# A change to a kernel

A Trainium2 kernel in Tile. Each change is traced through the code before it is run; then its result is given, and at the end why.

## The inputs

From the reference program:

~~~python
kernel_name = 'mk_seq_postln_d1_jaxref_r4_43dfb8'
~~~

The reference program's inputs, by name, type and shape:

~~~text
L0_attn_x: float32 [8, 1024, 256]
L0_attn_Wq: float32 [256, 1024]
L0_attn_bq: float32 [1024]
L0_attn_Wk: float32 [256, 1024]
L0_attn_bk: float32 [1024]
L0_attn_Wv: float32 [256, 1024]
L0_attn_bv: float32 [1024]
L0_attn_Wo: float32 [1024, 256]
L0_attn_bo: float32 [256]
L0_ffn_in_proj_w: float32 [768, 256]
L0_ffn_in_proj_b: float32 [768]
L0_ffn_out_proj_w: float32 [256, 256]
L0_ffn_out_proj_b: float32 [256]
L0_ffn_ln1_g: float32 [256]
L0_ffn_ln1_b: float32 [256]
L0_ffn_ln2_g: float32 [256]
L0_ffn_ln2_b: float32 [256]
L0_ffn_wg: float32 [256, 8]
L0_ffn_w1: float32 [8, 256, 1024]
L0_ffn_b1: float32 [8, 1024]
L0_ffn_w2: float32 [8, 1024, 256]
L0_ffn_b2: float32 [8, 256]
~~~

## The kernel

This version passes the check below. Parts that the changes do not touch are left out, as marked.

~~~python
from contextlib import ExitStack
import concourse.bass as bass
import concourse.tile as tile
from concourse import mybir
from concourse.masks import make_identity, make_upper_triangular
from concourse._compat import with_exitstack
FP = mybir.dt.float32
BF = mybir.dt.bfloat16
I32 = mybir.dt.int32
ET = mybir.EngineType
AF = mybir.ActivationFunctionType
ALU = mybir.AluOpType
AX = mybir.AxisListType
PSUM = bass.MemoryType.PSUM
P = 128
D = 256
DC = D // P
H1, C1 = 16, 64
HID = H1 * C1
L, N = 8, 1024
NT = L * N // P
NJ = N // P
E, FF = 8, 1024
FC = FF // P
CAP = L * N // E
PB = P // L
HW2 = 64
RW = 2 * D + 1
EARLY = 2
EPS = 1e-5
MASKED = 1e30
@with_exitstack
def fused_kernel(ctx: ExitStack, tc: tile.TileContext, a: dict, out: bass.AP):
    nc = tc.nc
    const = ctx.enter_context(tc.tile_pool(name="const", bufs=1))
    small = ctx.enter_context(tc.tile_pool(name="small", bufs=4))
    ident = const.tile([P, P], FP, name="ident")
    make_identity(nc, ident)
    mhalf = const.tile([P, 1], FP, name="mhalf")
    nc.gpsimd.memset(mhalf, -0.5)
    dram = ctx.enter_context(tc.tile_pool(name="dram", bufs=1, space=bass.MemoryType.DRAM))
    x1_d = dram.tile([L * N, D], FP, name="x1_d")
    lg_d = dram.tile([NJ, P, L, E], FP, name="lg_d")
    rows_d = dram.tile([L * N, RW], FP, name="rows_d")
    def norm_scalars(r, rs=None):
        st = small.tile([P, 6], FP, name="st")
        nc.vector.bn_stats(out=st, in_=r)
        mv = small.tile([P, 2], FP, name="mv")
        nc.vector.bn_aggr(out=mv, in_=st)
        ve = small.tile([P, 1], FP, name="ve")
        nc.gpsimd.tensor_scalar(ve, mv[:, 1:2], EPS, None, ALU.add)
        if rs is None:
            rs = small.tile([P, 1], FP, name="rs")
        nc.gpsimd.tensor_tensor(rs, ve, mhalf, ALU.pow)
        return mv[:, 0:1], rs
    both = ctx.enter_context(tc.tile_pool(name="both", bufs=1))
    share = {
        "wk": both.tile([P, DC, HID], FP, name="wk"),
        "wq": both.tile([P, DC, HID], FP, name="wq"),
        "wv": both.tile([P, DC, HID], FP, name="wv"),
        "bias": both.tile([P, 2, HID + 4 * E], FP, name="bias"),
        "V": both.tile([P, 2, H1, 4, 32], FP, name="V0"),
        "R": both.tile([P, 4, 8, C1], FP, name="R0"),
        "bqk": both.tile([P, 4], FP, name="bqk"),
        "in_b_v": both.tile([P, D + E], FP, name="row_in_b_v"),
        "wg": both.tile([P, DC, E], FP, name="wg"),
        "ww": both.tile([P, DC, 3, E], FP, name="ww"),
        "wrow": both.tile([P, 2, E], FP, name="wrow"),
        "mean": both.tile([P, E], FP, name="mean"),
        **{n: both.tile([P, DC], FP, name=f"col_{n}") for n in ("ln1_g", "ln1_b", "out_b")},
        "rep": both.tile([P, L, PB], BF, name="rep"),
        "other": both.tile([P, L, PB], BF, name="other"),
# ... lines 73 to 83 left out
    def matrix(t, axes):
        return t.rearrange(f"p {axes} -> p ({axes})")[:, : FC * D * (2 if axes == "j h u c" else 1)].rearrange("p (f d) -> p f d", d=D)
    V = matrix(share["V"], "j h u c")
# ... lines 87 to 92 left out
    late = ctx.enter_context(tc.tile_pool(name="late", bufs=1))
    keep = {
        "w12": late.tile([P, DC, E, D], FP, name="w12"),
        "acc": late.tile([P, E, D], FP, name="acc"),
        "hot": late.tile([P, E, NT], FP, name="hot"),
        "gain": late.tile([P, D], FP, name="gain"),
        "red": late.tile([P, NT], FP, name="red"),
# ... lines 100 to 104 left out
def constants(nc, late, keep):
    def new(name, shape):
        keep[name] = late.tile(shape, FP, name=name)
        return keep[name]
    def count(name, shape, pattern, base, step):
        nc.gpsimd.iota(
            new(name, shape), pattern=pattern, base=base, channel_multiplier=step, allow_small_or_imprecise_dtypes=True
        )
# ... lines 113 to 124 left out
def phase_a(tc, a, ident, x1_d, norm_scalars, share, view):
    nc = tc.nc
    G = 4
    NR = 4
    HT = 4
    TC = HT * C1
    T0 = (H1 - HT) // 2 * C1
    own = slice(T0, T0 + TC)
    levels = {"A": [(16, 0, 4)], "B": [(16, 4, 4)], "C": [(8, 0, 16)], "F": [(4, 0, 32), (2, 0, 64), (1, 0, 128), (0, 0, 256)]}
    inner = {1: (2, 3), 2: (0, 1)}
    chunk = [0, 1, 2, 5, 6, 7, 3, 4]
    slot = {c: s for s, c in enumerate(chunk)}
    with (
        tc.tile_pool(name="aw", bufs=1) as wp,
        tc.tile_pool(name="ax", bufs=2) as xp,
        tc.tile_pool(name="aone", bufs=1) as op,
        tc.tile_pool(name="atok", bufs=2) as tp,
        tc.tile_pool(name="apair", bufs=3, space=PSUM) as pq,
        tc.tile_pool(name="aps", bufs=1, space=PSUM) as pps,
        tc.manual_schedule(),
    ):
# ... lines 146 to 148 left out
        def load(t):
            xT = xp.tile([P, DC, P], FP, name="xT")
            nc.sync.dma_start(xT, xT_d[:, :, t * P : (t + 1) * P])
            xT_of[t] = xT
# ... lines 153 to 158 left out
        for i, n in enumerate(("k", "q")):
            bias[n] = share["bias"][:, i, :HID]
            nc.scalar.dma_start(bias[n], a[f"b{n}"].partition_broadcast(P))
        nc.vector.tensor_scalar(bias["q"], bias["q"], C1**-0.5, None, ALU.mult)
        bv = wp.tile([P, HID // P], FP, name="bv")
        bv_c = a["bv"].rearrange("(c p) -> p c", p=P)
        for to, of, n in ((0, 0, 3), (3, 5, 3), (6, 3, 2)):
            nc.scalar.dma_start(bv[:, to : to + n], bv_c[:, of : of + n], allow_slow_non_contiguous=True)
        wo = wp.tile([P, HID // P, D], FP, name="wo")
        nc.sync.dma_start(wo, a["Wo"].rearrange("(c p) d -> p c d", p=P))
        bo = wp.tile([P, D], FP, name="bo")
        nc.scalar.dma_start(bo, a["bo"].partition_broadcast(P))
        spare = [[wp.tile([P, 2, 512], FP, name=f"e{i}{j}") for j in range(2)] for i in range(3)]
        sel = wp.tile([P, 4, 32], BF, name="sel")
        late = wp.tile([P, 32], BF, name="late")
# ... lines 174 to 182 left out
        HH = HID // 2
        lim = {}
        for n, big in (("hi", 3e38), ("lo", -3e38)):
            lim[n] = wp.tile([P, HH], FP, name=f"lim_{n}")
            nc.vector.memset(lim[n], big)
            nc.vector.memset(lim[n].rearrange("p (h c) -> p h c", c=C1)[:, :, 0:1], -big)
        odd = wp.tile([P, 1], FP, name="odd")
        nc.vector.tensor_reduce(odd, ident.rearrange("p (t s) -> p s t", s=2)[:, 1, :], AX.X, ALU.add)
        minus = wp.tile([P, 4], FP, name="minus")
        nc.vector.tensor_reduce(
            minus, ident.rearrange("p (u a e) -> p a u e", u=4, a=4), AX.XY, ALU.add
        )
        nc.vector.tensor_scalar(minus, minus, odd, -1.0, ALU.mult, ALU.mult)
        NV = 2 * H1 - HT
        Rs, Ls, Vs = [], [], []
        for i in range(2):
            Ls.append(wp.tile([P, 16, 4, 32], FP, name=f"L{i}"))
            R = wp.tile([P, 4, 8, C1], FP, name=f"R{i}") if i else share["R"]
            nc.gpsimd.memset(R, 0.0)
            Rs.append(R)
            V = wp.tile([P, NV, 4, 32], FP, name=f"V{i}") if i else share["V"].rearrange("p j h u c -> p (j h) u c")[:, :NV]
# ... lines 204 to 207 left out
        def preset(i):
            nc.vector.tensor_copy(Ls[i], minus[:, None, :, None].to_broadcast([P, 16, 4, 32]))
        preset(0)
        event = wp.tile([1, 1], FP, name="event")
        wait = mybir.DependencyInfo(mybir.DependencyClass.Sync, mybir.DependencyReason.DATA)
        nd = wp.tile([P, 2, HID], FP, name="nd")
        Ss = [wp.tile([P, 4, 2 * G, C1], FP, name=f"S{i}") for i in range(2)]
        nc.gpsimd.memset(Ss[0][:, :, 2 * G - 2 :, 0:32], 0.0)
        nc.gpsimd.memset(Ss[1][:, :, :2, 0:32], 0.0)
        part = {w: wp.tile([P, 2, TC // 2], FP, name=f"part{w}") for w in (16, 8, 4, 2, 1)}
        corner = share["V"].rearrange("p j h u c -> p (j h u c)")[:, NV * P :].rearrange("p (s f) -> p s f", s=2)
        part[0] = corner
        state = {}
        def proj_k(t, half):
            if half == 0:
                state["k", t] = xp.tile([P, HID], FP, name="k")
            k = state["k", t]
            cols = slice(half * 512, half * 512 + 512)
            ps = pps.tile([P, 512], FP, name="ps")
            for c in range(DC):
                nc.tensor.matmul(ps, xT_of[t][:, c, :], w["k"][:, c, cols], start=c == 0, stop=c == DC - 1)
            nc.vector.tensor_tensor(k[:, cols], ps, bias["k"][:, cols], ALU.add)
        def proj_v(t, half):
            if half == 0:
                state["vT", t] = op.tile([P, HID // P, P], FP, name="vT")
            vT = state["vT", t]
            ps = pps.tile([P, 512], FP, name="ps")
# ... lines 235 to 250 left out
        def spread_v(t, ww, half):
            src = state["vT", t].rearrange("p i (w u a b) -> p i w u a b", w=2, u=4, a=4)
            for qd in (2 * half, 2 * half + 1):
                at, n = (H1, (H1 - HT) // 2) if qd % 2 else (0, H1 // 2)
                V = Vs[ww][:, at : at + 2 * n].rearrange("p (i r) u (a b) -> p i r u a b", r=2, a=4)
                for aa in range(4):
                    nc.vector.tensor_copy(
                        V[32 * aa : 32 * aa + 32, :, qd // 2, :, aa, 0:4],
                        src[32 * qd : 32 * qd + 32, :n, ww, :, aa, :],
                    )
        def proj_q(t, half):
            qm = state["qm", t]
            cols = slice(half * 512, half * 512 + 512)
            ps = pps.tile([P, 512], FP, name="ps")
            for c in range(DC):
                nc.tensor.matmul(ps, xT_of[t][:, c, :], w["q"][:, c, cols], start=c == 0, stop=c == DC - 1)
            nc.vector.scalar_tensor_tensor(
                qm[:, 0, cols], ps, C1**-0.5, bias["q"][:, cols], ALU.mult, ALU.add
            )
        def extrema(t, half):
            if half == 0:
                state["qm", t] = xp.tile([P, 2, HID], FP, name="qm")
            k = state["k", t]
            cols = slice(half * HH, half * HH + HH)
            hi = state["qm", t][:, 1, cols]
            nc.vector.tensor_tensor_scan(hi, lim["hi"], k[:, cols], 0.0, ALU.min, ALU.max)
            lo = op.tile([P, HH], FP, name="lo")
            state["scan", t, half] = nc.vector.tensor_tensor_scan(lo, lim["lo"], k[:, cols], 0.0, ALU.max, ALU.min)
            state["lo", t, half] = lo
        def products(t, half):
            qm = state["qm", t]
            cols = slice(half * HH, half * HH + HH)
            hi, lo = qm[:, 1, cols], state["lo", t, half]
            nc.gpsimd.tensor_tensor(hi, hi, qm[:, 0, cols], ALU.mult)
            nc.gpsimd.tensor_tensor(lo, lo, qm[:, 0, cols], ALU.mult)
        def maxima(t, half):
            hi, lo = state["qm", t][:, 1, half * HH : half * HH + HH], state["lo", t, half]
            nc.vector.tensor_tensor(hi, hi, lo, ALU.max)
        def build(t, r):
# ... lines 290 to 292 left out
            R = Rs[r % 2].rearrange("(x b s) c h i -> x b s c (h i)", b=4, s=2)
# ... lines 294 to 308 left out
        def gather(r):
            one = nc.gpsimd.memset(event, 0.0)
            for _, dma in state["moved"]:
                tc.add_manual_dep(one.ins, dma.ins.name, wait, reason="operands")
            state["ready", r % 2] = one, state["moved"]
        def scores(t, c, which):
            r = c // 2
            R, Lt = Rs[r % 2], Ls[r % 2]
            h0 = (c % 2) * G
            pair = [pq.tile([P, 2, 512], FP, name="pair") for _ in range(2)]
            bank = [pair[u // 2][:, u % 2, :] for u in range(4)]
            heads = range(2 * which, 2 * which + 2) if which < 2 else range(4)
            n = 64 if which < 2 else 32
            g = c % 4
            free = inner.get(g, ()) if which == 2 else ()
            at = 0 if which < 2 or 0 not in free else 256
            width = 256 if free else 512
            masked = [h for h in heads if h not in free]
            for x, h in sorted(enumerate(heads), key=lambda xh: xh[1] not in free):
                if h == masked[0]:
                    for u in range(4):
                        pr = slice(32 * u, 32 * u + 32)
                        nc.tensor.matmul(
                            bank[u][:, at : at + width].rearrange("p (n i) -> p n i", i=n)[:, :, 0:32],
                            sel[pr].rearrange("p a j -> p (a j)"),
                            late[pr, None, :].to_broadcast([32, width // n, 32]),
                            start=True,
                            stop=False,
                            skip_group_check=True,
                        )
                jb = 0 if which < 2 or h in free else 1
                for u in range(4):
                    pr = slice(32 * u, 32 * u + 32)
                    one = nc.tensor.matmul(
                        bank[u][:, x * 4 * n : (x + 1) * 4 * n].rearrange("p (b i) -> p b i", i=n),
                        Lt[pr, 2 * (h0 + h) + jb].rearrange("p a j -> p (a j)"),
                        R[pr, :, h0 + h, 64 - n :],
                        start=h in free,
                        stop=h in free or h == masked[-1],
                        skip_group_check=True,
                    )
                    ready, moved = state["ready", r % 2]
                    tc.add_manual_dep(one.ins, ready.ins.name, wait, reason="operands")
                    for part_, dma in moved:
                        if part_ is None or part_ == u:
                            tc.declare_no_dep(one.ins, dma.ins, reason="waited for by the event")
            es = spare.pop(0)
            for i in range(2):
                nc.scalar.activation(es[i], pair[i], AF.Exp)
            state["e", t, c, which] = es
        def sums(t, c, which):
            ww, g = divmod(c, 4)
            h0 = g * G
            ps = pps.tile([P, 512], FP, name="sum")
            alone = which == "inner"
            heads = inner[g] if alone else (2 * which, 2 * which + 1)
            e2 = state["e", t, c, 2]
            for x, h in enumerate(heads):
                hp = h0 + h
                v = 2 * slot[hp // 2] + hp % 2
                if alone:
                    dst = ps[:, x * P : (x + 1) * P].rearrange("p (b i) -> p b i", b=4)
                else:
                    dst = ps[:, x * 256 : (x + 1) * 256].rearrange("p (b i) -> p b i", b=4)
                    e = state["e", t, c, which]
                    for u in range(4):
                        nc.tensor.matmul(
                            dst[32 * u : 32 * u + 32],
                            Vs[ww][:, v, u, :],
                            e[u // 2][:, u % 2, x * 256 : (x + 1) * 256].rearrange("p (b i) -> p b i", b=4),
                            start=True,
                            stop=False,
                            skip_group_check=True,
                        )
                    dst = dst[:, :, 32:]
                for u in range(4):
                    nc.tensor.matmul(
                        dst[32 * u : 32 * u + 32],
                        Vs[ww][:, v if alone else H1 + v, u, :],
                        e2[u // 2][:, u % 2, h * P : (h + 1) * P].rearrange("p (b i) -> p b i", b=4),
                        start=alone,
                        stop=True,
                        skip_group_check=True,
                    )
            last = alone or which == 1 and g not in inner
            if not alone:
                spare.append(state.pop(("e", t, c, which)))
            if last:
                spare.append(state.pop(("e", t, c, 2)))
            S = Ss[g // 2]
            at = G * (g % 2) + heads[0]
            i0 = 32 if alone else 0
            nc.scalar.copy(
                S[:, :, at : at + 2, i0:].rearrange("p b h i -> p h b i"),
                ps[:, : 8 * (C1 - i0)].rearrange("p (h b i) -> p h b i", h=2, b=4),
            )
            if last and g % 2 == 1:
                tok = nd[64 * ww : 64 * ww + 64].rearrange("(x b) s f -> x b s f", b=4)
                Sx = S.rearrange("(x b) c h i -> x b c (h i)", b=8)
                for b in range(4):
                    for s in range(2):
                        nc.gpsimd.dma_start(
                            tok[:, b, s, (h0 - G) * C1 : (h0 + G) * C1], Sx[:, 4 if s else b, b, :]
                        )
        def token_v(t, ps):
            n = TC // P
            for i in range(n):
                nc.tensor.transpose(ps[:, (2 + i) * P : (3 + i) * P], state["vT", t][:, HID // P - n + i, :], ident)
            state["vt", t] = xp.tile([P, TC], FP, name="vt")
            state["pv", t] = ps
        def token_v_out(t):
            nc.scalar.copy(state["vt", t], state["pv", t][:, 2 * P : 2 * P + TC])
        def token_row(row, level, second):
            w, b, nb = level
            if w:
                return row.rearrange("p (b z i) -> p b z i", z=2, i=w)[:, b : b + nb, second, :]
            return row
        def token_tiles(t, n):
            tiles = []
            flat, at = None, 0
            for w, b, nb in levels[n]:
                if w > 1:
                    if flat is None:
                        size = sum(x * x * y for x, _, y in levels[n] if x > 1)
                        flat = (tp if n != "F" else op).tile([P, size], FP, name="s" if n != "F" else "s4")
# ... lines 434 to 440 left out
        def token_scores(t, n):
            token_tiles(t, n)
            for level, s in zip(levels[n], state["s", t, n][1]):
                w = level[0]
                k, q = token_row(state["k", t][:, own], level, 0), token_row(state["qm", t][:, 0, own], level, 1)
                if w > 1:
                    shape = [P, level[2], w, w]
                    k, q = k[:, :, None, :].to_broadcast(shape), q[:, :, :, None].to_broadcast(shape)
                nc.vector.tensor_tensor(s, k, q, ALU.mult)
        def token_less(t, n):
            for level, s in zip(levels[n], state["s", t, n][1]):
                w = level[0]
                m = token_row(state["qm", t][:, 1, own], level, 1)
                if w > 1:
                    m = m[:, :, :, None].to_broadcast([P, level[2], w, w])
                one = nc.gpsimd.tensor_tensor(s, s, m, ALU.subtract)
                if n == "A" and t + 1 < NT:
                    tc.add_manual_dep(one.ins, state["scan", t + 1, 0].ins.name, wait, reason="behind the scans")
        def token_exp(t, n):
            flat, tiles = state["s", t, n]
            nc.scalar.activation(flat, flat, AF.Exp)
            for level, s in zip(levels[n], tiles):
                if level[0] < 2:
                    nc.scalar.activation(s, s, AF.Exp)
        def token_weigh(t, n):
            for level, s in zip(levels[n], state["s", t, n][1]):
                w, b, nb = level
                v = token_row(state["vt", t], level, 0)
                if w < 2:
                    num = part[w][:, 0, :]
                    nc.vector.tensor_tensor(num[:, :, None] if w else num, s, v, ALU.mult)
                    continue
                nc.vector.tensor_reduce(token_place(level, 1), s, AX.X, ALU.add)
                nc.vector.tensor_tensor(s, s, v[:, :, None, :].to_broadcast([P, nb, w, w]), ALU.mult)
        def token_place(level, z):
            w, b, nb = level
            return part[w][:, z, :].rearrange("p (b i) -> p b i", i=w)[:, b : b + nb, :]
        def token_sums(t, n):
            for level, s in zip(levels[n], state["s", t, n][1]):
                if level[0] > 1:
                    nc.vector.tensor_reduce(token_place(level, 0), s, AX.X, ALU.add)
        columns = (slice(0, T0), own, slice(T0 + TC, HID))
        def invert(t, n):
            if n == 0:
                state["att", t] = op.tile([P, HID], FP, name="att")
# ... lines 486 to 496 left out
        def divide(t, n):
            att, cols = state["att", t], columns[n]
            nc.vector.tensor_tensor(att[:, cols], att[:, cols], nd[:, 0, cols], ALU.mult)
        def store(t):
            nc.sync.dma_start(x1_d[t * P : (t + 1) * P, :], state["x1o", t])
        def turn(t):
            state["attT", t] = op.tile([P, HID // P, P], FP, name="attT")
            ps = pq.tile([P, 2, 512], FP, name="pair").rearrange("p a (c t) -> p (a c) t", t=P)
            for c in range(HID // P):
                nc.tensor.transpose(ps[:, c, :], state["att", t][:, c * P : (c + 1) * P], ident)
            nc.scalar.copy(state["attT", t], ps)
        def residual(t):
            xr = xp.tile([P, D], FP, name="xr")
            nc.sync.dma_start(xr, x_d[:, t, :])
            state["xr", t] = xr
        def residual_bias(t):
            xr = state["xr", t]
            nc.gpsimd.tensor_tensor(xr, xr, bo, ALU.add)
        def output_v(t):
            ps = pps.tile([P, 512], FP, name="ps")
            if t + 1 < NT:
                token_v(t + 1, ps)
            if 0 < t <= NT:
                state["po", t - 1] = ps
                output(t - 1, 0)
        def output_o(t):
            if t > 0:
                output(t - 1, 1)
            if t + 1 < NT:
                token_v_out(t + 1)
        def output(t, half):
            attT, ps = state["attT", t], state["po", t]
            for c in range(4 * half, 4 * half + 4):
                nc.tensor.matmul(
                    ps[:, :D], attT[:, c, :], wo[:, c, :], start=c == 0, stop=c == HID // P - 1
                )
            if half == 1:
                r = op.tile([P, D], FP, name="r")
                nc.vector.tensor_tensor(r, ps[:, :D], state["xr", t], ALU.add)
                state["r", t] = r, norm_scalars(r)
        def normal(t):
            r, (mean, rs) = state["r", t]
            o = op.tile([P, D], FP, name="x1o")
            nc.vector.tensor_scalar(o, r, mean, rs, ALU.subtract, ALU.mult)
            state["x1o", t] = o
# ... lines 542 to 555 left out
        def lead_mask():
            rep, other = share["rep"], share["other"]
            nc.vector.memset(rep, 0.0)
            nc.vector.memset(other, 0.0)
            for h in range(2):
                r = slice(h * HW2, h * HW2 + PB)
                nc.vector.tensor_copy(rep[r], ident[r, None, r].to_broadcast([PB, L, PB]))
                nc.vector.tensor_scalar(other[r], rep[r], -1.0, MASKED, ALU.add, ALU.mult)
            bqk = share["bqk"]
            nc.vector.tensor_scalar(bqk[:, 0:2], bqk[:, 0:2], HW2**-0.5, None, ALU.mult)
        def lead_logits():
            def column(n):
                return share[n][:, :, None].to_broadcast([P, DC, E])
# ... lines 569 to 573 left out
            ps = pq.tile([P, 2, 512], FP, name="pair")
# ... lines 575 to 591 left out
        def lead_turn(k):
            ps = pq.tile([P, 2, 512], FP, name="pair")
# ... lines 594 to 604 left out
        def lead_qk(c, which):
            xT = view["xT"].rearrange("p c b l n -> p c (b l n)")
            ch = which * DC + c
            ps = pq.tile([P, 2, 512], FP, name="pair")
# ... lines 609 to 624 left out
        def lead_v(k):
            xT = view["xT"].rearrange("p c b l n -> p c b (l n)")
            ps = pq.tile([P, 2, 512], FP, name="pair")
# ... lines 628 to 692 left out
        def side(t, job):
            if job is None:
                return
            which, fn, *args = job
            tt = t + {"+": 1, "": 0, "-": -1, "--": -2, "all": 0}[which]
            if 0 <= tt < NT or which == "all":
                fn(tt, *args)
# ... lines 700 to 712 left out
        token_v(0, pps.tile([P, 512], FP, name="ps"))
        token_v_out(0)
# ... lines 715 to 720 left out
        before = None
# ... lines 722 to 765 left out
def phase_b(tc, a, ident, x1_d, rows_d, lg_d, keep, norm_scalars, share, view):
    nc = tc.nc
    HW = 64
    B = P // L
    NB = P // B
    with (
        tc.tile_pool(name="bw", bufs=1) as wp,
        tc.tile_pool(name="bgroup", bufs=2) as gp,
        tc.tile_pool(name="bx", bufs=1) as xp,
        tc.tile_pool(name="bwork", bufs=2) as kp,
        tc.tile_pool(name="bsc", bufs=2, space=PSUM) as p2,
        tc.tile_pool(name="bps", bufs=1, space=PSUM) as p1,
        tc.tile_pool(name="bfill", bufs=3, space=PSUM) as pf,
        tc.manual_schedule(),
    ):
        wi, bqk, rep, other = view["wi"], share["bqk"], share["rep"], share["other"]
        ww, wrow = share["ww"], share["wrow"]
        rows = {"in_b_v": share["in_b_v"]}
        for n in ("out_b", "ln1_g", "ln1_b", "ln2_b"):
            rows[n] = wp.tile([P, D + E], FP, name=f"row_{n}")
            nc.scalar.dma_start(rows[n][:, :D], a[n].partition_broadcast(P))
        wout = wp.tile([P, DC, D + E], FP, name="wout")
        nc.sync.dma_start(wout[:, :, :D], a["out_wT"].rearrange("(c p) f -> p c f", p=P))
        outw = wp.tile([P, DC, D], FP, name="outw")
        nc.sync.dma_start(outw, a["out_w"].rearrange("(c p) f -> p c f", p=P))
        b1 = wp.tile([P, FC, E], FP, name="b1")
# ... lines 792 to 795 left out
        G = {("x", 0): view["x"][0], ("x", 1): view["x"][1], ("qk", 0): view["qk"], ("v", 0): view["v"]}
# ... lines 797 to 800 left out
        def beside():
            ps = pf.tile([P, 512], FP, name="fill")
            for k in range(DC):
                for c in range(DC):
                    nc.tensor.matmul(
                        ps[:, k * E : (k + 1) * E],
                        outw[:, c, k * P : (k + 1) * P],
                        ww[:, c, 0, :],
                        start=c == 0,
                        stop=c == DC - 1,
                    )
            nc.vector.tensor_copy(wout[:, :, D:], ps[:, : DC * E].rearrange("p (k e) -> p k e", k=DC))
        def load_x(j):
            G["x", j] = view["x"][j % 3] if j % 3 < 2 else xp.tile([P, L, D], FP, name="x")
            nc.sync.dma_start(G["x", j], x1_v[j])
        def turn_x(j, l0):
            if l0 == 0:
                G["xT", j] = view["xT"]
                G["qk", j] = xp.tile([P, DC, 2, N], FP, name="qk") if j % 2 else view["qk"]
            ps = pf.tile([P, 512], FP, name="fill")
# ... lines 821 to 831 left out
        def project_qk(j, c, which, half):
# ... lines 833 to 835 left out
            ps = pf.tile([P, 512], FP, name="fill")
# ... lines 837 to 847 left out
        def project_v(j, b):
            xT = G["xT", j].rearrange("p c b l n -> p c b (l n)")
            if b == 0:
                G["v", j] = xp.tile([P, NB, D + E], FP, name="v") if j % 2 else view["v"]
            ps = pf.tile([P, 512], FP, name="fill")
            for d in range(DC):
                nc.tensor.matmul(
                    ps[:, : D + E], xT[:, d, b, :], wi[:, d, 2 * D :], start=d == 0, stop=d == DC - 1
                )
            nc.vector.tensor_tensor(G["v", j][:, b, :], ps[:, : D + E], rows["in_b_v"], ALU.add)
            if b == NB - 1:
                move_logits(j)
        def move_logits(j):
            for l in range(L):
                nc.sync.dma_start(
                    lg_d[j].rearrange("(b n) l e -> l n b e", n=B)[l],
                    G["v", j][l * B : (l + 1) * B, :, D:],
                )
            G["lg", j] = xp.tile([P, L, E], FP, name="lg", bufs=2)
            nc.sync.dma_start(G["lg", j], lg_d[j])
        def scores(j, c, ib):
            qk = G["qk", j]
            sc = p2.tile([P, 2, 512], FP, name="sc")
# ... lines 871 to 891 left out
            mx = kp.tile([P, 8], FP, name="mx")
            nc.vector.tensor_reduce(mx, sc.rearrange("p h (b k) -> p (h b) k", b=4), AX.X, ALU.max)
            nc.vector.tensor_scalar(mx, mx, -1.0, None, ALU.mult)
            s = kp.tile([P, 8, P], FP, name="s")
            sm = kp.tile([P, 8], FP, name="sm")
            return sc, mx, s, sm
        def weights(state, half):
            sc, mx, s, sm = state
            for g in range(4 * half, 4 * half + 4):
                nc.scalar.activation(
                    s[:, g, :],
                    sc[:, g // 4, (g % 4) * P : (g % 4 + 1) * P],
                    AF.Exp,
                    bias=mx[:, g : g + 1],
                    accum_out=sm[:, g : g + 1],
                )
        def normed(state):
            sc, mx, s, sm = state
            nc.vector.reciprocal(sm, sm)
            nc.vector.tensor_tensor(s, s, sm[:, :, None].to_broadcast([P, 8, P]), ALU.mult)
        def turn_s(state):
            pt, s = state[0], state[2]
            for g in range(8):
                nc.tensor.transpose(pt[:, g // 4, (g % 4) * P : (g % 4 + 1) * P], s[:, g, :], ident)
            sT = kp.tile([P, 8, P], FP, name="sT")
            nc.scalar.copy(sT, pt)
            return sT
        def weighted(j, c, ib, sT):
            if c == 0 and ib == 0:
                G["oT", j] = gp.tile([P, DC, L, P], FP, name="oT")
            ps = pf.tile([P, 512], FP, name="fill")
# ... lines 923 to 937 left out
        def residual(j, l0):
            xb = kp.tile([P, 2, D], FP, name="xb")
            nc.gpsimd.tensor_tensor(
                xb, G["x", j][:, l0 : l0 + 2, :], rows["out_b"][:, None, :D].to_broadcast([P, 2, D]), ALU.add
            )
            G["xb", j, l0] = xb
        def output(j, l):
            if l == 0:
                G["rs", j] = gp.tile([P, L], FP, name="rs")
            if l % 2 == 0:
                G["r", j, l] = kp.tile([P, 2, D], FP, name="r"), G["xb", j, l], []
            r, xb, scalars = G["r", j, l - l % 2]
            r, xb = r[:, l % 2, :], xb[:, l % 2, :]
            ps = pf.tile([P, 512], FP, name="fill")
# ... lines 952 to 959 left out
        def normal(j, l0):
            r, _, sc = G["r", j, l0]
            yx = kp.tile([P, 2, 2 * D], FP, name="yx")
# ... lines 963 to 978 left out
        def over_experts(v):
            return v[:, :, None].to_broadcast([P, L, E])
        def exps(j):
            lg = G["lg", j]
            nc.vector.tensor_tensor(lg, lg, over_experts(G["rs", j]), ALU.mult)
            nc.vector.tensor_tensor(lg, lg, wrow[:, None, 1, :].to_broadcast([P, L, E]), ALU.add)
            top = kp.tile([P, L], FP, name="top")
            nc.vector.tensor_reduce(top, lg, AX.X, ALU.max)
            nc.vector.tensor_tensor(lg, lg, over_experts(top), ALU.subtract)
            nc.scalar.activation(lg, lg, AF.Exp)
        def choice(j):
            lg = G["lg", j]
            total = kp.tile([P, L], FP, name="total")
# ... lines 992 to 994 left out
            gate = kp.tile([P, L, 1], FP, name="gate")
# ... lines 996 to 1002 left out
        def load_expert(e, piece, w1=True):
            f0 = piece * 2 * P
            G["we", e, piece] = []
            for n in ("w1", "w2") if w1 else ("w2",):
                w = kp.tile([P, 2, D], FP, name=n)
                src = a["w1T" if n == "w1" else n][e, f0 : f0 + 2 * P, :]
                nc.sync.dma_start(w, src.rearrange("(c p) d -> p c d", p=P))
                G["we", e, piece].append(w)
        def expert(e, piece):
            w1, w2 = G["we", e, piece]
            if piece == 0:
                G["pw", e] = p1.tile([P, 512], FP, name="pw")
# ... lines 1015 to 1032 left out
        def expert_bias(e, piece):
            for i in range(2):
                fc = piece * 2 + i
                nc.vector.scalar_tensor_tensor(
                    acc[:, e, :], G["we", e, piece][-1][:, i, :], b1[:, fc, e : e + 1], acc[:, e, :], ALU.mult, ALU.add
                )
        def fills(j):
            o = [[], [], [], []]
            nxt, prv = j + 1, j - 1
            N = nxt < NJ
            O = prv >= 0
            X = 0 <= j < E - EARLY
            def put(part, ok, fn, *args):
                if ok:
                    o[part].append((fn, *args))
# ... lines 1048 to 1099 left out
        before = None
# ... lines 1101 to 1104 left out
                def some(k):
                    for _ in range(k):
                        if work and not (n == 0 and before and work[0][0] is output):
                            fn, *args = work.pop(0)
                            fn(*args)
# ... lines 1110 to 1139 left out
def phase_c(tc, a, ident, rows_d, keep, out, view):
    nc = tc.nc
    ST = CAP // P
    Q = 4
    NQ = NT // Q
    with (
        tc.tile_pool(name="cone", bufs=1) as op,
        tc.tile_pool(name="cwork", bufs=4) as kp,
        tc.tile_pool(name="crow", bufs=6) as gp,
        tc.tile_pool(name="cnorm", bufs=3) as np_,
        tc.tile_pool(name="cp", bufs=3, space=PSUM) as pp,
        tc.tile_pool(name="cw", bufs=1, space=PSUM) as pw,
        tc.tile_pool(name="cq", bufs=4, space=PSUM) as pq,
        tc.manual_schedule(),
    ):
        hot, red, first, place = keep["hot"], keep["red"], keep["first"], keep["place"]
        flat = hot.rearrange("p e t -> p (e t)")
        def new(name, shape=(P, NT)):
            return op.tile(list(shape), FP, name=name)
        def tt(o, x, y, alu):
            nc.vector.tensor_tensor(o, x, y, alu)
        ex = {e: view["experts"][e % 3] for e in range(EARLY, EARLY + 3)}
        wait = mybir.DependencyInfo(mybir.DependencyClass.Sync, mybir.DependencyReason.DATA)
        def load(e, halves=(0, 1), behind=None):
            if 0 in halves:
                ex[e] = view["experts"][e % 3]
            for h in halves:
                fs = slice(h * FC // 2, (h + 1) * FC // 2)
                for w, n in zip(ex[e], ("w1T", "w2")):
                    one = nc.sync.dma_start(w[:, fs, :], a[n][e].rearrange("(c p) d -> p c d", p=P)[:, fs, :])
                    if behind is not None:
                        tc.add_manual_dep(one.ins, behind.ins.name, wait, reason="transfers in turn with the rows")
        halves = [(e, h) for e in range(EARLY + 4, E) for h in range(2)]
        def load_behind(q):
            if q % 2 == 0 and halves:
                e, h = halves.pop(0)
                load(e, (h,), st["turned", q])
        def expert(e, fc):
            w1, w2 = ex[e]
            if fc == 0:
                ex["w", e] = pw.tile([P, DC * D], FP, name="pw")
# ... lines 1181 to 1194 left out
        pieces = [(e, fc) for e in range(EARLY, E) for fc in range(FC)]
        def some(k):
            for _ in range(k):
                if pieces:
                    expert(*pieces.pop(0))
        p_in = pp.tile([P, 512], FP, name="ps")
        nc.tensor.matmul(p_in, keep["before"], flat, start=True, stop=True)
        p_tot = pp.tile([P, 512], FP, name="ps")
        nc.tensor.matmul(p_tot, keep["ones"], flat, start=True, stop=True)
        slot = new("slot")
# ... lines 1205 to 1216 left out
        p_over = pp.tile([P, 512], FP, name="ps")
        nc.tensor.matmul(p_over[:, :NT], keep["before"], over, start=True, stop=True)
# ... lines 1219 to 1223 left out
        free = new("free", (P, E))
# ... lines 1225 to 1242 left out
        ALL = [P, NT, E]
# ... lines 1244 to 1265 left out
        K, KD = 8, 2
        p_tok = pq.tile([P, 512], FP, name="pr")
        column = keep["column"]
        for k in range(NT // K):
            ts = slice(K * k, K * k + K)
            is_low = np_.tile([P, K, P], BF, name="is_low")
# ... lines 1272 to 1277 left out
            is_high = np_.tile([P, K, NT], BF, name="is_high")
# ... lines 1279 to 1284 left out
            both = np_.tile([P, K, 2, NT], BF, name="both")
# ... lines 1286 to 1305 left out
        token = op.tile([P, NT], I32, name="token")
# ... lines 1307 to 1313 left out
        gap = op.tile([1, 1], FP, name="gap")
        def gather(q, i):
            if i == 0:
                st["g", q] = gp.tile([P, Q, RW], FP, name="g")
            t = Q * q + i
            nc.gpsimd.indirect_dma_start(
                out=st["g", q][:, i, :],
                out_offset=None,
                in_=rows_d,
                in_offset=bass.IndirectOffsetOnAxis(ap=token[:, t : t + 1], axis=0),
            )
        def turned(q, pair):
            g = st["g", q]
            pt = pp.tile([P, 512], FP, name="ps")
# ... lines 1328 to 1333 left out
            xT = kp.tile([P, 4, P], FP, name="xT")
# ... lines 1335 to 1337 left out
        def product(q, pair):
            e = Q * q // ST
            xT = st["xT", q, pair]
            pr = pq.tile([P, 512], FP, name="pr")
# ... lines 1342 to 1360 left out
        def spread(q, k, i, row):
            turn = q + 1 + k
            if turn not in moments:
                moments[turn] = kp.tile([P, 2, Q, 2], FP, name="mv"), set()
            moments[turn][1].add(k)
            s6 = kp.tile([P, 6], FP, name="s6")
            nc.vector.bn_stats(out=s6, in_=row)
            nc.vector.bn_aggr(out=moments[turn][0][:, k, i, :], in_=s6)
        def blend(q, pair):
            g, pr = st["g", q], st["pr", q, pair]
            if pair == 0:
                st["gate", q] = kp.tile([P, Q], FP, name="gate")
                tt(st["gate", q], g[:, :, 2 * D], valid[:, Q * q : Q * q + Q], ALU.mult)
                st["z", q] = np_.tile([P, Q, D], FP, name="z")
# ... lines 1375 to 1385 left out
        def roots(turn):
            if turn in moments:
                mv, ks = moments[turn]
                mv = mv[:, min(ks) : max(ks) + 1]
                h = kp.tile([P, 2, Q], FP, name="h")[:, : len(ks)]
                nc.scalar.activation(h, mv[:, :, :, 1], AF.Sqrt, bias=keep["quarter"], scale=0.25)
                st["h", turn] = mv, h, min(ks)
        def scales(turn):
            if turn in moments:
                mv, h, k0 = st["h", turn]
                n = mv.shape[1]
                ve = kp.tile([P, 2, Q], FP, name="ve")[:, :n]
                rs = kp.tile([P, 2, Q], FP, name="rs")[:, :n]
                nm = kp.tile([P, 2, Q], FP, name="nm")[:, :n]
# ... lines 1400 to 1406 left out
        def normed(k, q):
            src, dst = st["zn"[k], q], np_.tile([P, Q, D], FP, name="no"[k])
            rs, nm = st["scale", k, q]
            for i in range(Q):
                nc.scalar.activation(
                    dst[:, i, :], src[:, i, :], AF.Identity, bias=nm[:, i : i + 1], scale=rs[:, i : i + 1]
                )
            st["no"[k], q] = dst
        def join(q):
            n = st["n", q]
            tt(n, n, keep["gain"][:, None, :].to_broadcast([P, Q, D]), ALU.mult)
            tt(n, n, st["g", q][:, :, D : 2 * D], ALU.add)
            for i in range(Q):
                spread(q, 1, i, n[:, i, :])
# ... lines 1421 to 1465 left out
def kernel(**inputs):
# ... lines 1467 to 1470 left out
    at = {n[len("L0_attn_") :]: x for n, x in v.items() if n.startswith("L0_attn_")}
# ... lines 1472 to 1495 left out
    aps = {
        n[len("in_") :]: nc.dram_tensor(n, w.shape, mybir.dt.from_np(w.dtype), kind="ExternalInput").ap()
        for n, w in arrays.items()
    }
    out = nc.dram_tensor("out", (L * N, D), FP, kind="ExternalOutput").ap()
# ... lines 1501 to 1505 left out
~~~

## The check

Each version is built for the chip and then run in the instruction-level simulator with its race detector on. The run must end, and the outputs must be finite and agree with the reference within bounds. A version can fail by a data race, a semaphore race, a deadlock, NaN or inf, wrong values, a read of memory that it has not written, or a refusal by the build. The simulator fills memory that was never written with NaN and refuses most reads of bytes that still belong to an earlier tile. Tile gives a tile its slot at its first write; tiles of one tag take their slots in the order in which the code first writes them, while other ready work may be reordered; a deadlock over slots is found when the kernel is built.

## Change 1, to the kernel above

~~~diff
--- before.py
+++ after.py
@@ -126,13 +126,29 @@
     nc = tc.nc
     G = 4
     NR = 4
-    HT = 4
-    TC = HT * C1
-    T0 = (H1 - HT) // 2 * C1
+    T0, TC = 352, 320
     own = slice(T0, T0 + TC)
-    levels = {"A": [(16, 0, 4)], "B": [(16, 4, 4)], "C": [(8, 0, 16)], "F": [(4, 0, 32), (2, 0, 64), (1, 0, 128), (0, 0, 256)]}
+    nb = TC // 32
+    levels = {
+        "A": [(16, 0, nb // 2)],
+        "B": [(16, nb // 2, nb // 2)],
+        "C": [(8, 0, 2 * nb)],
+        "F": [(4, 0, 4 * nb), (2, 0, 8 * nb), (1, 0, 16 * nb), (0, 0, TC)],
+    }
+    both_heads = ((0, 0, 64, True), (1, 0, 64, True))
+    last_heads = ((2, 0, 64, True), (3, 0, 64, True))
+    whole = {0: both_heads, 1: last_heads, 2: tuple((h, 1, 32, True) for h in range(4))}
+    plan = {
+        0: whole,
+        1: {0: both_heads, 2: ((0, 1, 32, True), (2, 0, 32, False), (3, 0, 32, False))},
+        2: {
+            1: ((2, 0, 32, False), (3, 0, 64, True)),
+            2: ((0, 0, 32, False), (1, 0, 32, False), (2, 1, 32, True), (3, 1, 32, True)),
+        },
+        3: whole,
+    }
     inner = {1: (2, 3), 2: (0, 1)}
-    chunk = [0, 1, 2, 5, 6, 7, 3, 4]
+    chunk = [0, 1, 5, 6, 7, 2, 3, 4]
     slot = {c: s for s, c in enumerate(chunk)}
     with (
         tc.tile_pool(name="aw", bufs=1) as wp,
@@ -162,7 +178,7 @@
         nc.vector.tensor_scalar(bias["q"], bias["q"], C1**-0.5, None, ALU.mult)
         bv = wp.tile([P, HID // P], FP, name="bv")
         bv_c = a["bv"].rearrange("(c p) -> p c", p=P)
-        for to, of, n in ((0, 0, 3), (3, 5, 3), (6, 3, 2)):
+        for to, of, n in ((0, 0, 2), (2, 5, 3), (5, 2, 3)):
             nc.scalar.dma_start(bv[:, to : to + n], bv_c[:, of : of + n], allow_slow_non_contiguous=True)
         wo = wp.tile([P, HID // P, D], FP, name="wo")
         nc.sync.dma_start(wo, a["Wo"].rearrange("(c p) d -> p c d", p=P))
@@ -183,7 +199,7 @@
         HH = HID // 2
         lim = {}
         for n, big in (("hi", 3e38), ("lo", -3e38)):
-            lim[n] = wp.tile([P, HH], FP, name=f"lim_{n}")
+            lim[n] = wp.tile([P, HH], BF, name=f"lim_{n}")
             nc.vector.memset(lim[n], big)
             nc.vector.memset(lim[n].rearrange("p (h c) -> p h c", c=C1)[:, :, 0:1], -big)
         odd = wp.tile([P, 1], FP, name="odd")
@@ -193,7 +209,7 @@
             minus, ident.rearrange("p (u a e) -> p a u e", u=4, a=4), AX.XY, ALU.add
         )
         nc.vector.tensor_scalar(minus, minus, odd, -1.0, ALU.mult, ALU.mult)
-        NV = 2 * H1 - HT
+        NV = 2 * H1 - TC // C1
         Rs, Ls, Vs = [], [], []
         for i in range(2):
             Ls.append(wp.tile([P, 16, 4, 32], FP, name=f"L{i}"))
@@ -213,7 +229,7 @@
         nd = wp.tile([P, 2, HID], FP, name="nd")
         Ss = [wp.tile([P, 4, 2 * G, C1], FP, name=f"S{i}") for i in range(2)]
         nc.gpsimd.memset(Ss[0][:, :, 2 * G - 2 :, 0:32], 0.0)
-        nc.gpsimd.memset(Ss[1][:, :, :2, 0:32], 0.0)
+        nc.gpsimd.memset(Ss[1][:, :, :3, 0:32], 0.0)
         part = {w: wp.tile([P, 2, TC // 2], FP, name=f"part{w}") for w in (16, 8, 4, 2, 1)}
         corner = share["V"].rearrange("p j h u c -> p (j h u c)")[:, NV * P :].rearrange("p (s f) -> p s f", s=2)
         part[0] = corner
@@ -251,11 +267,11 @@
         def spread_v(t, ww, half):
             src = state["vT", t].rearrange("p i (w u a b) -> p i w u a b", w=2, u=4, a=4)
             for qd in (2 * half, 2 * half + 1):
-                at, n = (H1, (H1 - HT) // 2) if qd % 2 else (0, H1 // 2)
-                V = Vs[ww][:, at : at + 2 * n].rearrange("p (i r) u (a b) -> p i r u a b", r=2, a=4)
+                r, at, n = qd // 2, H1 * (qd % 2), 8 - qd % 2 * (2 + qd // 2)
+                V = Vs[ww][:, at + r : at + r + 2 * n - 1 : 2].rearrange("p i u (a b) -> p i u a b", a=4)
                 for aa in range(4):
                     nc.vector.tensor_copy(
-                        V[32 * aa : 32 * aa + 32, :, qd // 2, :, aa, 0:4],
+                        V[32 * aa : 32 * aa + 32, :, :, aa, 0:4],
                         src[32 * qd : 32 * qd + 32, :n, ww, :, aa, :],
                     )
         def proj_q(t, half):
@@ -317,34 +333,35 @@
             h0 = (c % 2) * G
             pair = [pq.tile([P, 2, 512], FP, name="pair") for _ in range(2)]
             bank = [pair[u // 2][:, u % 2, :] for u in range(4)]
-            heads = range(2 * which, 2 * which + 2) if which < 2 else range(4)
-            n = 64 if which < 2 else 32
-            g = c % 4
-            free = inner.get(g, ()) if which == 2 else ()
-            at = 0 if which < 2 or 0 not in free else 256
-            width = 256 if free else 512
-            masked = [h for h in heads if h not in free]
-            for x, h in sorted(enumerate(heads), key=lambda xh: xh[1] not in free):
+            work = plan[c % 4][which]
+            n = max(w[2] for w in work)
+            starts, at = {}, 0
+            for h, jb, m, mask in work:
+                starts[h] = at
+                at += 4 * m
+            fill = [starts[w[0]] for w in work if w[3]]
+            masked = [w[0] for w in work if w[3]]
+            a0, a1 = fill[0], fill[-1] + 4 * n
+            for h, jb, m, mask in sorted(work, key=lambda w: w[3]):
                 if h == masked[0]:
                     for u in range(4):
                         pr = slice(32 * u, 32 * u + 32)
                         nc.tensor.matmul(
-                            bank[u][:, at : at + width].rearrange("p (n i) -> p n i", i=n)[:, :, 0:32],
+                            bank[u][:, a0:a1].rearrange("p (n i) -> p n i", i=n)[:, :, 0:32],
                             sel[pr].rearrange("p a j -> p (a j)"),
-                            late[pr, None, :].to_broadcast([32, width // n, 32]),
+                            late[pr, None, :].to_broadcast([32, (a1 - a0) // n, 32]),
                             start=True,
                             stop=False,
                             skip_group_check=True,
                         )
-                jb = 0 if which < 2 or h in free else 1
                 for u in range(4):
                     pr = slice(32 * u, 32 * u + 32)
                     one = nc.tensor.matmul(
-                        bank[u][:, x * 4 * n : (x + 1) * 4 * n].rearrange("p (b i) -> p b i", i=n),
+                        bank[u][:, starts[h] : starts[h] + 4 * m].rearrange("p (b i) -> p b i", i=m),
                         Lt[pr, 2 * (h0 + h) + jb].rearrange("p a j -> p (a j)"),
-                        R[pr, :, h0 + h, 64 - n :],
-                        start=h in free,
-                        stop=h in free or h == masked[-1],
+                        R[pr, :, h0 + h, 64 - m :],
+                        start=not mask,
+                        stop=not mask or h == masked[-1],
                         skip_group_check=True,
                     )
                     ready, moved = state["ready", r % 2]
@@ -354,54 +371,51 @@
                             tc.declare_no_dep(one.ins, dma.ins, reason="waited for by the event")
             es = spare.pop(0)
             for i in range(2):
-                nc.scalar.activation(es[i], pair[i], AF.Exp)
-            state["e", t, c, which] = es
+                nc.scalar.activation(es[i][:, :, :at], pair[i][:, :, :at], AF.Exp)
+            state["e", t, c, which] = es, starts
         def sums(t, c, which):
             ww, g = divmod(c, 4)
             h0 = g * G
             ps = pps.tile([P, 512], FP, name="sum")
             alone = which == "inner"
             heads = inner[g] if alone else (2 * which, 2 * which + 1)
-            e2 = state["e", t, c, 2]
-            for x, h in enumerate(heads):
+            groups = (2,) if alone else (which, 2)
+            spans, at = [], 0
+            for h in heads:
                 hp = h0 + h
                 v = 2 * slot[hp // 2] + hp % 2
-                if alone:
-                    dst = ps[:, x * P : (x + 1) * P].rearrange("p (b i) -> p b i", b=4)
-                else:
-                    dst = ps[:, x * 256 : (x + 1) * 256].rearrange("p (b i) -> p b i", b=4)
-                    e = state["e", t, c, which]
+                todo = [(k, w) for k in groups for w in plan[g][k] if w[0] == h]
+                width = max(w[2] for _, w in todo)
+                dst = ps[:, at : at + 4 * width].rearrange("p (b i) -> p b i", b=4)
+                spans.append((at, width))
+                at += 4 * width
+                for x, (k, (_, jb, n, _)) in enumerate(todo):
+                    e, starts = state["e", t, c, k]
                     for u in range(4):
                         nc.tensor.matmul(
-                            dst[32 * u : 32 * u + 32],
-                            Vs[ww][:, v, u, :],
-                            e[u // 2][:, u % 2, x * 256 : (x + 1) * 256].rearrange("p (b i) -> p b i", b=4),
-                            start=True,
-                            stop=False,
+                            dst[32 * u : 32 * u + 32, :, width - n :],
+                            Vs[ww][:, H1 * jb + v, u, :],
+                            e[u // 2][:, u % 2, starts[h] : starts[h] + 4 * n].rearrange("p (b i) -> p b i", b=4),
+                            start=x == 0,
+                            stop=x == len(todo) - 1,
                             skip_group_check=True,
                         )
-                    dst = dst[:, :, 32:]
-                for u in range(4):
-                    nc.tensor.matmul(
-                        dst[32 * u : 32 * u + 32],
-                        Vs[ww][:, v if alone else H1 + v, u, :],
-                        e2[u // 2][:, u % 2, h * P : (h + 1) * P].rearrange("p (b i) -> p b i", b=4),
-                        start=alone,
-                        stop=True,
-                        skip_group_check=True,
-                    )
             last = alone or which == 1 and g not in inner
             if not alone:
-                spare.append(state.pop(("e", t, c, which)))
+                spare.append(state.pop(("e", t, c, which))[0])
             if last:
-                spare.append(state.pop(("e", t, c, 2)))
+                spare.append(state.pop(("e", t, c, 2))[0])
             S = Ss[g // 2]
-            at = G * (g % 2) + heads[0]
-            i0 = 32 if alone else 0
-            nc.scalar.copy(
-                S[:, :, at : at + 2, i0:].rearrange("p b h i -> p h b i"),
-                ps[:, : 8 * (C1 - i0)].rearrange("p (h b i) -> p h b i", h=2, b=4),
-            )
+            to = G * (g % 2) + heads[0]
+            pieces = [(0, 2)] if spans[0][1] == spans[1][1] else [(0, 1), (1, 1)]
+            for x, nh in pieces:
+                start, width = spans[x]
+                nc.scalar.copy(
+                    S[:, :, to + x : to + x + nh, C1 - width :].rearrange("p b h i -> p h b i"),
+                    ps[:, start : start + 4 * nh * width].rearrange("p (h b i) -> p h b i", h=nh, b=4),
+                )
+            if alone and c == 6 and t + 1 < NT:
+                token_v_more(t + 1, ps, 2 * P)
             if last and g % 2 == 1:
                 tok = nd[64 * ww : 64 * ww + 64].rearrange("(x b) s f -> x b s f", b=4)
                 Sx = S.rearrange("(x b) c h i -> x b c (h i)", b=8)
@@ -411,13 +425,21 @@
                             tok[:, b, s, (h0 - G) * C1 : (h0 + G) * C1], Sx[:, 4 if s else b, b, :]
                         )
         def token_v(t, ps):
-            n = TC // P
-            for i in range(n):
-                nc.tensor.transpose(ps[:, (2 + i) * P : (3 + i) * P], state["vT", t][:, HID // P - n + i, :], ident)
-            state["vt", t] = xp.tile([P, TC], FP, name="vt")
+            for i in range(2):
+                nc.tensor.transpose(ps[:, (2 + i) * P : (3 + i) * P], state["vT", t][:, HID // P - 2 + i, :], ident)
+            state["vt", t] = op.tile([P, TC], FP, name="vt")
             state["pv", t] = ps
+        def token_v_more(t, ps, at):
+            for x, (ch, r) in enumerate(((2, slice(96, 128)), (5, slice(0, 32)))):
+                nc.tensor.transpose(
+                    ps[:, at + 32 * x : at + 32 * x + 32], state["vT", t][r, slot[ch], :], ident[r, r]
+                )
+            for x in range(2):
+                nc.scalar.copy(
+                    state["vt", t][:, (TC - 32) * x : (TC - 32) * x + 32], ps[:, at + 32 * x : at + 32 * x + 32]
+                )
         def token_v_out(t):
-            nc.scalar.copy(state["vt", t], state["pv", t][:, 2 * P : 2 * P + TC])
+            nc.scalar.copy(state["vt", t][:, 32 : TC - 32], state["pv", t][:, 2 * P :])
         def token_row(row, level, second):
             w, b, nb = level
             if w:
@@ -506,7 +528,7 @@
                 nc.tensor.transpose(ps[:, c, :], state["att", t][:, c * P : (c + 1) * P], ident)
             nc.scalar.copy(state["attT", t], ps)
         def residual(t):
-            xr = xp.tile([P, D], FP, name="xr")
+            xr = op.tile([P, D], FP, name="xr")
             nc.sync.dma_start(xr, x_d[:, t, :])
             state["xr", t] = xr
         def residual_bias(t):
@@ -711,6 +733,7 @@
         spread_v(0, 0, 0)
         spread_v(0, 0, 1)
         token_v(0, pps.tile([P, 512], FP, name="ps"))
+        token_v_more(0, state["pv", 0], 0)
         token_v_out(0)
         preset(1)
         extrema(0, 1)
~~~

### Trace

1. Hunks in order.
- Constants: `T0, TC = 352, 320`, `nb` = 10, larger `levels`, a `plan` table, `chunk` = [0,1,5,6,7,2,3,4].
- `bv` loads follow the new order.
- `lim` becomes BF.
- `NV` = 32 − 5 = 27; resizes `V1` and `corner`.
- The `Ss[1]` memset covers 3 heads.
- `spread_v`: strided slices of `Vs`.
- `scores`: column ranges in the `pair` banks, start/stop, Exp over `:at`.
- `sums`: spans in the `sum` bank, copies to `S`, a call to `token_v_more`.
- `token_v`: `vt` moves from `xp` (2 slots) to `op` (1 slot). `token_v_more` adds two transposes and two copies.
- `xr` moves to `op`.
- The prologue calls `token_v_more(0, state["pv", 0], 0)`.

2. Constants and order. `slot` = {0:0, 1:1, 5:2, 6:3, 7:4, 2:5, 3:6, 4:7}. The `bv` loads put chunks 0,1 at 0:2, chunks 5,6,7 at 2:5 and chunks 2,3,4 at 5:8, matching `chunk`. `own` = 352:672 = upper half of head 5, heads 6 to 9, lower half of head 10; 352 = 11·32, so the 32-wide blocks stay aligned. How `proj_v` orders `wv` is left out.

3. `corner` and `V`. `share["V"]` has 4096 elements per partition; 27·128 = 3456 leaves 640 = 2×320, which is `[2, TC]`. In `spread_v`: qd=0 gives 0..14 step 2 (n=8); qd=2 gives 1..15; qd=1 gives `16:27:2`, 6 entries up to 26; qd=3 gives `17:26:2`, 5 entries up to 25. All are below 27. Do reads at `H1*jb + v` hit written entries? Head 4 has v=10, index 26, written by qd=1. Head 10 has v=4, index 20; head 11 gives 21. Head 5 would need 27, and `plan[1][2]` has no `(1, 1, …)` entry, so it is never read.

4. `lim` in BF. 3e38 lies below the bf16 maximum of about 3.39e38, so it stays finite, and the scan outputs `hi` and `lo` remain FP. The values serve only as clamps.

5. `scores`, written-bits. `plan[1][2]`: starts 0/128/256, `at`=384, a0:a1 = 0:128, n=32. Unmasked heads 2 and 3 go first with `start=True` and end. The mask matmul then clears the bank's bits and writes 0:128, and head 0 adds onto it. `plan[2][1]`: n=64, starts 0/128, a0:a1 = 128:384; the mask fills the first 32 columns of each 64; head 3 adds there and overwrites the rest, whose bits are clear. `plan[2][2]`: a0:a1 = 256:512, as before. The Exp reads `[:, :, :at]`, all written. Row tile u writes only `bank[u]`, four distinct banks.

6. `sums`. g=1, which=0: head 0 has two terms, head 1 one, both width 64, one piece of 512 columns. g=2, which=1: head 2 has span (0,32) with two terms; head 3 has span (128,64), ending at 384; the widths differ, so two copies run. Head 3's `start=True` comes after head 2's group is complete. The alone case uses 0:256. Does `S` keep unwritten bytes? Head 10 is index 2 of `Ss[1]`, copied only at `32:`; `Ss[1][:, :, :3, 0:32]` zeroes its lower half. The combining in `invert` is left out.

7. `vt` coverage. `token_v_out` writes 32:288 from `pv[:, 256:]`, 256 columns, slots 6 and 7 = chunks 3 and 4 = columns 384:640. `token_v_more` writes 0:32 from chunk 2, partitions 96:128 (256+96 = 352 to 384), and 288:320 from chunk 5, partitions 0:32 (640 to 672). The values are the right ones and the tile is fully written.

8. The two new transposes and their neighbours on TensorE. For t=0, `at`=0:
- x=0: out `ps[:, 0:32]`, in `vT[96:128, 5, :]`, `ident[96:128, 96:128]`.
- x=1: out `ps[:, 32:64]`, in `vT[0:32, 2, :]`, `ident[0:32, 0:32]`.

Both are legal by shape: 32 contraction rows, 128 output partitions, 32 columns. The operands' start partitions set the row tile: 96 for the first, 0 for the second. `ps` is `[P, 512]` FP, one 2 KiB bank, and both outputs cover all four quadrants. The loop issues them back to back, with the copies in a second loop after both. Does anything order them beyond the queue? The columns are disjoint, and no other engine's access to the bank sits between them. The Trainium skill, "TensorE: Matmul & The Clock Gate", states that 32-row matmuls in distinct row groups run concurrently, starting a few ns apart. The Trainium skill, "PSUM — Partial Sum Buffer", states that different row tiles may not access one bank at the same time, that software has to synchronise them, and that the collision goes by bank and quadrant, whatever the addresses. Tile gives two TensorE instructions queue order only, which does not cover writes from different row tiles into one bank. This pair is an unordered PSUM bank conflict, first in the prologue and again at `at`=256 (columns 256:288 and 288:320 of `sum`) for every t+1 < 64.

9. The call inside `sums`. Columns 256:320 lie clear of 0:256. The ScalarE copy to `S` and the transposes share the bank across two engines, which Tile serialises. The transposes clear bits after the sum groups have stopped, so no partial sum is lost. `state["vt", t + 1]` must exist by c=6; the schedule that decides it is left out.

10. Single slots. `vt` for t+1 is first written by `token_v_out` or `token_v_more` on ScalarE and now needs the slot that `token_weigh(t, …)` reads. If that copy stood ahead of `token_exp(t, …)` under `manual_schedule`, the build would find a slot deadlock. `xr` for t+1 likewise waits for `output(t, 1)`. The ordering lines are left out, so neither is decided here.

11. Space. Growth in bytes per partition: `part` 5×256 = 1280, `s` 2×1024 = 2048, `s4` 768. Savings: `lim` 2048, `V1` 512, `vt` 768, `xr` 1024. The net is −256. PSUM tags are unchanged.

12. Weighing. Indices, written-bits and coverage close in steps 2 to 7. A deadlock or a missing key at build time is possible but rests on omitted lines. The conflict of step 8 is printed in full, is independent of the schedule and is reached in the prologue, before any output is formed. The forecast is a build that succeeds and a run stopped by the race detector at the second transpose of `token_v_more(0, …)`.

Verdict before the run: it fails with a data race (chance of passing: 13 in 100).

### Result

The version failed with a data race.

~~~text
PsumBankConflict: PSUM bank conflict (core 0): PE WRITE(ps_274) and the earlier PE WRITE(ps_274) both use PSUM bank 6, partitions 0-31, and nothing orders them: the earlier instruction is PE instruction #27 and engine PE is only synchronized with PE instructions through #24. PSUM collision: two Tensor Engine matmuls from different row tiles (stationary operands at SBUF partitions 96 and 0, tiling mode 32x128) write the same PSUM bank quadrant (partitions 0-127 and 0-127) without ordering. The PE array runs different row tiles of one tiling mode concurrently; on trn2 this is NRT error 1004 (PSUM_COLLISION) at 4 or more fp32 columns per matmul and silently wrong sums at 1-2 columns.
Prior Instruction I-278 :  PE Matmult out=[dt.float32@ps_274_set:[[512, 128], [1, 32]]] in=[dt.float32@ident_61_set+12384:[[128, 32], [1, 32]], dt.float32@vT_237_set+98944:[[1024, 32], [1, 128]]] start_tensor_calc=True stop_tensor_calc=True is_transpose=True tile_size=(32, 128) tile_position=(96, 0) 
Current Instruction I-279 :  PE Matmult out=[dt.float32@ps_274_set+32:[[512, 128], [1, 32]]] in=[dt.float32@ident_61_set:[[128, 32], [1, 32]], dt.float32@vT_237_set+256:[[1024, 32], [1, 128]]] start_tensor_calc=True stop_tensor_calc=True is_transpose=True tile_size=(32, 128) tile_position=(0, 0)  update:S[PE_49]+=4
~~~

## Trying a fix

Step 8 found it: I-278 (row tile 96) and I-279 (row tile 0) in `token_v_more` both write bank 6 of `ps_274`. Contracting all 128 partitions against 32 identity columns removes row tiling at both calls, without making TensorE wait for a copy.

~~~diff
--- before.py
+++ after.py
@@ -432,6 +432,6 @@
         def token_v_more(t, ps, at):
             for x, (ch, r) in enumerate(((2, slice(96, 128)), (5, slice(0, 32)))):
-                nc.tensor.transpose(
-                    ps[:, at + 32 * x : at + 32 * x + 32], state["vT", t][r, slot[ch], :], ident[r, r]
+                nc.tensor.matmul(
+                    ps[:, at + 32 * x : at + 32 * x + 32], state["vT", t][:, slot[ch], :], ident[:, r], start=True, stop=True
                 )
             for x in range(2):
~~~

Both matmuls now use all row groups, so queue order suffices. The identity columns select rows 96 to 127 and 0 to 31, giving the same values at the same 32 columns. The other rows are multiplied by zero and must be finite, which a fully written `vT` supplies. No tile or wait is added. The single slots of `vt` and `xr`, decided by left-out schedule lines, remain the main risk; a pass is likely. Chance of passing: 77 in 100.

The patched version passed the check.

The patched version passed, though it was not run on a chip. It cures the fault: both writes now contract over all 128 partitions, so no two row tiles share the bank, and no wait is added. It gives up the two narrow 32-row transposes; the rest of the change stays. The one hunk mends both calls of `token_v_more`. That `vT` is fully written rests partly on left-out lines of `proj_v`.

## Why change 1 failed

The rule is in the Trainium skill, "PSUM — Partial Sum Buffer": different row tiles may not access one bank at the same time, and software must synchronise them. Before the change `vt` was filled only through the transposes of `token_v`, which take all 128 partitions, so queue order was enough. With 32 fp32 columns per write, the pair puts a chip at error 1004, so the harm is real (chip not run). In the patched version the second `start=True` clears bits only, so the first 32 columns keep their data.

The trace in hindsight. The forecast of a data race was right, and step 8 decided it, down to the prologue call. Step 10's doubts about single-slot `vt` and `xr` and step 9's about `state["vt", t + 1]` rested on left-out lines; the patched version builds and ends, so no slot deadlock, missing key or lack of space arose. Steps 2 and 6 left `proj_v` and `invert` open; the patched version keeps all of that, and its outputs agree with the reference in the simulator. The second conflict, at `at`=256, was not reached in the failing run; the same hunk removes it.

To carry over. When a change adds matmuls or PE transposes that contract over only part of the 128 partitions, such as the 32-partition slices here, compare the row tiles of those that nothing orders: different row tiles of one tiling mode that write the same bank and quadrant can collide even on disjoint columns, unless each has its own PSUM tile or a wait or an explicit drain lies between them. Where the other rows are finite, contracting all 128 partitions against a slice of the identity avoids the row tiles altogether.
